# Filler transposes that keep TensorE warm through the routing tail and before the expert tiles, with the per-batch post-attention steps respaced

A Trainium2 kernel in raw Bass, reviewed for correctness before it was run.

## The reference

~~~python
import numpy as np
import jax
import jax.numpy as jnp
def _softmax(x, axis=-1):
    return jax.nn.softmax(x, axis=axis)
def _gelu(x):
    return jax.nn.gelu(x, approximate=True)
def _silu(x):
    return jax.nn.silu(x)
def _sigmoid(x):
    return jax.nn.sigmoid(x)
def _layernorm(x, axis=-1, eps=1e-05):
    m = jnp.mean(x, axis=axis, keepdims=True)
    v = jnp.var(x, axis=axis, keepdims=True)
    return (x - m) / jnp.sqrt(v + eps)
def _scatter_add(tgt, idx, src, axis=0):
    return tgt.at[idx].add(src)
def _segment_sum(src, seg, n):
    return jax.ops.segment_sum(src, seg, n)
kernel_name = 'mk_xattn_ffn_d1_seqx_r8_1e18ba'
def setup_inputs(seed: int=0):
    np.random.seed(seed)
    _w = jnp.asarray
    def _rec_inputs():
        import jax
        import jax.numpy as jnp
        _rk = jax.random.key(seed)
        x = 7.22e-05 + 1 * jax.random.normal(jax.random.fold_in(_rk, 1), (4, 512, 128), jnp.float32)
        _lenS = 512 - jax.random.randint(jax.random.fold_in(_rk, 7), (4,), 0, max(1, 512 // 4) + 1, jnp.int32)
        _lenS2 = 77 - jax.random.randint(jax.random.fold_in(_rk, 8), (4,), 0, max(1, 77 // 4) + 1, jnp.int32)
        _ctx_768P = jax.random.normal(jax.random.fold_in(_rk, 11), (4, 16, 96), jnp.float32)
        _ctx_768c = jax.random.dirichlet(jax.random.fold_in(_rk, 511), 0.3 * jnp.ones((16,), jnp.float32), (4, 77))
        _ctx_768t = jnp.einsum('bsk,bkd->bsd', _ctx_768c, _ctx_768P)
        _ctx_768t = _ctx_768t * jax.lax.rsqrt(jnp.mean(jnp.square(_ctx_768t)) + 1e-12) * 0.953939
        ctx_768 = -0.000191848 + 0.999787 * (_ctx_768t + 0.3 * jax.random.normal(jax.random.fold_in(_rk, 611), (4, 77, 96), jnp.float32))
        return (x, ctx_768)
    x, ctx_768 = _rec_inputs()
    def _L0_xattn_setup():
        import jax, jax.numpy as jnp
        import numpy as np
        N_HEADS = 16
        key = jax.random.key(seed)
        ks = jax.random.split(key, 8)
        b, l, m = (8, 128, 128)
        d_embed, d_cross = (128, 96)
        s_q = 1.0 / np.sqrt(d_embed)
        s_kv = 1.0 / np.sqrt(d_cross)
        return {'x': jax.random.normal(ks[0], (b, l, d_embed), jnp.float32), 'y': jax.random.normal(ks[1], (b, m, d_cross), jnp.float32), 'Wq': jax.random.normal(ks[2], (d_embed, d_embed), jnp.float32) * s_q, 'bq': jax.random.normal(ks[3], (d_embed,), jnp.float32) * 0.01, 'Wkv': jax.random.normal(ks[4], (2 * d_embed, d_cross), jnp.float32) * s_kv, 'bkv': jax.random.normal(ks[5], (2 * d_embed,), jnp.float32) * 0.01, 'Wo': jax.random.normal(ks[6], (d_embed, d_embed), jnp.float32) * s_q, 'bo': jax.random.normal(ks[7], (d_embed,), jnp.float32) * 0.01}
    _L0_xattn_all = _L0_xattn_setup()
    _L0_xattn_in = {k: v for k, v in _L0_xattn_all.items() if k in ('Wq', 'bq', 'Wkv', 'bkv', 'Wo', 'bo')}
    del _L0_xattn_all
    def _L0_ffn_setup():
        import jax, jax.numpy as jnp
        import numpy as np
        B, S, H = (2, 256, 128)
        E, I, K = (8, 512, 2)
        def _moe_forward(x, gate_w, wg, wu, wd):
            b, s, h = x.shape
            x_flat = x.reshape(-1, h)
            logits = x_flat @ gate_w.T
            top_v, top_i = jax.lax.top_k(logits, K)
            probs = jax.nn.softmax(top_v.astype(jnp.float32), axis=-1).astype(logits.dtype)
            one_hot = jax.nn.one_hot(top_i, E, dtype=probs.dtype)
            combine = jnp.einsum('tk,tke->et', probs, one_hot)
            def body(acc, ws):
                wge, wue, wde, we = ws
                hidden = jax.nn.silu(x_flat @ wge.T) * (x_flat @ wue.T)
                return (acc + we[:, None] * (hidden @ wde.T), None)
            out, _ = jax.lax.scan(body, jnp.zeros_like(x_flat), (wg, wu, wd, combine))
            return out.reshape(b, s, h)
        key = jax.random.key(seed)
        ks = jax.random.split(key, 5)
        scale_h = 1.0 / np.sqrt(H)
        scale_i = 1.0 / np.sqrt(I)
        x = jax.random.normal(ks[0], (B, S, H), dtype=jnp.float32)
        gate_w = jax.random.normal(ks[1], (E, H), dtype=jnp.float32) * scale_h
        wg = jax.random.normal(ks[2], (E, I, H), dtype=jnp.float32) * scale_h
        wu = jax.random.normal(ks[3], (E, I, H), dtype=jnp.float32) * scale_h
        wd = jax.random.normal(ks[4], (E, H, I), dtype=jnp.float32) * scale_i
        return {'x': x, 'gate_w': gate_w, 'wg': wg, 'wu': wu, 'wd': wd}
    _L0_ffn_all = _L0_ffn_setup()
    _L0_ffn_in = {k: v for k, v in _L0_ffn_all.items() if k in ('gate_w', 'wg', 'wu', 'wd')}
    del _L0_ffn_all
    return {'x': x, 'ctx_768': ctx_768, 'L0_xattn_Wq': _L0_xattn_in['Wq'], 'L0_xattn_bq': _L0_xattn_in['bq'], 'L0_xattn_Wkv': _L0_xattn_in['Wkv'], 'L0_xattn_bkv': _L0_xattn_in['bkv'], 'L0_xattn_Wo': _L0_xattn_in['Wo'], 'L0_xattn_bo': _L0_xattn_in['bo'], 'L0_ffn_gate_w': _L0_ffn_in['gate_w'], 'L0_ffn_wg': _L0_ffn_in['wg'], 'L0_ffn_wu': _L0_ffn_in['wu'], 'L0_ffn_wd': _L0_ffn_in['wd']}
def reference(x, ctx_768, L0_xattn_Wq, L0_xattn_bq, L0_xattn_Wkv, L0_xattn_bkv, L0_xattn_Wo, L0_xattn_bo, L0_ffn_gate_w, L0_ffn_wg, L0_ffn_wu, L0_ffn_wd):
    import jax
    import jax.numpy as jnp
    def _L0_xattn_ref(x, y, Wq, bq, Wkv, bkv, Wo, bo):
        import jax, jax.numpy as jnp
        import numpy as np
        N_HEADS = 16
        b, l, d = x.shape
        m = y.shape[1]
        h = N_HEADS
        dh = d // h
        q = (jnp.einsum('bld,ed->ble', x, Wq) + bq).reshape(b, l, h, dh)
        kv = (jnp.einsum('bmc,ec->bme', y, Wkv) + bkv).reshape(b, m, h, 2 * dh)
        k, v = (kv[..., :dh], kv[..., dh:])
        scale = 1.0 / jnp.sqrt(jnp.asarray(dh, x.dtype))
        att = jax.nn.softmax(jnp.einsum('blhd,bmhd->blmh', q, k) * scale, axis=2)
        out = jnp.einsum('blmh,bmhd->blhd', att, v).reshape(b, l, d)
        return jnp.einsum('bld,ed->ble', out, Wo) + bo
    def _L0_ffn_ref(x, gate_w, wg, wu, wd):
        import jax, jax.numpy as jnp
        import numpy as np
        B, S, H = (2, 256, 128)
        E, I, K = (8, 512, 2)
        def _moe_forward(x, gate_w, wg, wu, wd):
            b, s, h = x.shape
            x_flat = x.reshape(-1, h)
            logits = x_flat @ gate_w.T
            top_v, top_i = jax.lax.top_k(logits, K)
            probs = jax.nn.softmax(top_v.astype(jnp.float32), axis=-1).astype(logits.dtype)
            one_hot = jax.nn.one_hot(top_i, E, dtype=probs.dtype)
            combine = jnp.einsum('tk,tke->et', probs, one_hot)
            def body(acc, ws):
                wge, wue, wde, we = ws
                hidden = jax.nn.silu(x_flat @ wge.T) * (x_flat @ wue.T)
                return (acc + we[:, None] * (hidden @ wde.T), None)
            out, _ = jax.lax.scan(body, jnp.zeros_like(x_flat), (wg, wu, wd, combine))
            return out.reshape(b, s, h)
        return _moe_forward(x, gate_w, wg, wu, wd)
    x = x + _L0_xattn_ref(_layernorm(x, axis=-1), ctx_768, L0_xattn_Wq, L0_xattn_bq, L0_xattn_Wkv, L0_xattn_bkv, L0_xattn_Wo, L0_xattn_bo)
    x = x + _L0_ffn_ref(_layernorm(x, axis=-1), L0_ffn_gate_w, L0_ffn_wg, L0_ffn_wu, L0_ffn_wd)
    return x
_drawn_inputs = setup_inputs
def setup_inputs(seed=0):
    import zlib
    import numpy as np
    out = dict(_drawn_inputs(seed))
    spreads = {}
    factors = {'L0_xattn_bq': 4.011}
    for name, (base, spread) in spreads.items():
        noise = np.random.default_rng([zlib.crc32(name.encode()), seed]).standard_normal(out[name].shape)
        drawn = base * np.exp(spread * noise) if base else spread * noise
        out[name] = jnp.asarray(drawn.astype(out[name].dtype))
    for name, factor in factors.items():
        out[name] = (out[name] * factor).astype(out[name].dtype)
    return out
~~~

## The kernel before

This version passed the check below.

Parts that the change does not touch are left out, as marked.

~~~python
from contextlib import ExitStack
import concourse.bass as bass
from concourse import mybir
ALU = mybir.AluOpType
ACT = mybir.ActivationFunctionType
F32 = mybir.dt.float32
F32R = mybir.dt.float32r
BF16 = mybir.dt.bfloat16
U32 = mybir.dt.uint32
X = mybir.AxisListType.X
P = 128
B, L, D = 4, 512, 128
LT = L // P
NT = B * LT
M, C = 77, 96
H, DH = 16, 8
G = 4
QD = H // G
E, I, TOPK = 8, 512, 2
IC = I // P
EPS = 1e-5
SCALE = float(DH) ** -0.5
ROW_HI, ROW_LO, ROW_KLO, ROW_MAX = 0, 8, 16, 24
SPAN = B * L + P
TILES = B * L * TOPK // P + E - 1
DUMMY = TILES - B * L * TOPK // P
ROWW = D + 2
RET = B * L * TOPK
LAST = TILES - 1
STAGED = 5
WARM = 24
def xattn_moe(nc, x, ctxT, wq, bq, wk, wv, wo, bo, gateT, wgu, wd, low, out):
    xg = nc.dram_tensor("xg", (E * SPAN + DUMMY * P, ROWW), F32, kind="Internal").ap()
    yr = nc.dram_tensor("yr", (RET + P, D), F32, kind="Internal").ap()
    with ExitStack() as ctx:
        def sb(name, shape, dt=F32):
            return ctx.enter_context(nc.sbuf_tensor(name, shape, dt))
        def sem(name):
            return ctx.enter_context(nc.semaphore(name))
        xb = sb("xb", [P, B, LT, D])
        ctxT_s = sb("ctxT_s", [C + 1, B * M])
        wq_s = sb("wq_s", [D, QD, P])
        bq_s = sb("bq_s", [P, QD])
        wk_s = sb("wk_s", [C + 1, QD, P])
        wv_s = sb("wv_s", [C + 1, D])
        wo_s = sb("wo_s", [D, D])
        bo_s = sb("bo_s", [P, D])
        gateT_s = sb("gateT_s", [D, E])
        wgu_s = sb("wgu_s", [D, STAGED, 2 * I])
        split = sb("split", [P, E, 2, 2 * I], F32R)
        whi, wlo = split[:, :, 0], split[:, :, 1]
        split_words = split[:].rearrange("p e n w -> p (e n w)")
        KS, KS_AT = QD * B * G * M, E * 2 * 2 * I - QD * B * G * M
        wd_s = sb("wd_s", [P, E, IC * D])
        ident = sb("ident", [P, P])
        before = sb("before", [P, P], BF16)
        ones = sb("ones", [P, P], BF16)
        negpow = sb("negpow", [P, LT])
        low_rows = sb("low_rows", [P, 2])
        q_lo, k_lo = low_rows[:, 0:1], low_rows[:, 1:2]
        lane = sb("lane", [P, E])
        ret_row = sb("ret_row", [P, NT, TOPK])
        stat = sb("stat", [P, LT, 6])
        mv1 = sb("mv1", [P, B, LT, 2])
        ve1 = sb("ve1", [P, B, LT])
# ... lines 66 to 69 left out
        Q_AT = 4
# ... lines 71 to 77 left out
        ER = 4
# ... lines 79 to 87 left out
        rstd2 = sb("rstd2", [P, LT])
        xs = sb("xs", [P, NT, TOPK, ROWW])
        xn = xs[:, :, 0, 0:D].rearrange("p (b t) d -> p b t d", b=B)
        yb = xs[:].rearrange("p t k w -> p (t k w)")[:, 0:NT * TOPK * D].rearrange("p (t k d) -> p t k d", k=TOPK, d=D)
        x2T = sb("x2T", [D, L])
        lg = sb("lg", [P, LT, E])
        top = sb("top", [P, LT, 8])
        topi = sb("topi", [P, LT, 8], U32)
        topf = sb("topf", [P, LT, TOPK])
        pick = sb("pick", [P, TOPK, LT, E])
        chosen = sb("chosen", [P, LT, E], BF16)
        gap = sb("gap", [P, LT])
# ... lines 100 to 102 left out
        pos = sb("pos", [P, LT, E])
        posk = sb("posk", [P, TOPK, LT, E])
        rowf = sb("rowf", [P, TOPK, LT])
        row = sb("row", [P, NT, TOPK], U32)
        base = sb("base", [P, E])
        steps128 = sb("steps128", [1, NT])
        tile_no = sb("tile_no", [1, TILES])
        count = sb("count", [1, E])
        more = sb("more", [1, E, NT])
        ntile = sb("ntile", [1, E])
        one8 = sb("one8", [1, E])
# ... lines 114 to 130 left out
        work = [ctx.enter_context(nc.psum_tensor(f"work{n}", [P, 512], F32)) for n in range(3)]
        opv = ctx.enter_context(nc.psum_tensor("opv", [P, 512], F32))
        st = ctx.enter_context(nc.psum_tensor("st", [P, G, 512], F32))
        hT_bank = [opv, work[2]]
        s_x = [sem(f"s_xin{b}") for b in range(B)]
        s_wk = sem("s_wk"); s_wq = sem("s_wq"); s_wvo = sem("s_wvo"); s_wgu = [sem(f"s_wgu{e}") for e in range(E)]; s_wd = sem("s_wd")
        s_id = sem("s_id"); s_cst = sem("s_cst"); s_pool = sem("s_pool")
        s_dve = sem("s_dve")
        s_stat1 = sem("s_stat1"); s_rstd1 = sem("s_rstd1"); s_xn = sem("s_xn"); s_xb = sem("s_xb")
        s_kps = sem("s_kps"); s_kr = sem("s_kr"); s_ksr = sem("s_ksr"); s_kz = sem("s_kz")
        s_ks = sem("s_ks"); s_ks2 = sem("s_ks2")
        s_vps = sem("s_vps"); s_vp = sem("s_vp")
        s_xT = sem("s_xT"); s_xnT = sem("s_xnT")
        s_q = sem("s_q"); s_qt = sem("s_qt"); s_qs = sem("s_qs")
        s_l = sem("s_l"); s_mx = sem("s_mx"); s_nt = sem("s_nt"); s_nmp = sem("s_nmp"); s_nm = sem("s_nm")
        s_nmd = [sem(f"s_nmd{n}") for n in range(2)]
        s_s = sem("s_s"); s_e = sem("s_e"); s_pv = sem("s_pv"); s_osb = sem("s_osb")
        s_ot = sem("s_ot"); s_an = sem("s_an"); s_at = sem("s_at"); s_anT = sem("s_anT")
        s_wo = sem("s_wo"); s_x2 = sem("s_x2"); s_stat2 = sem("s_stat2"); s_rstd2 = sem("s_rstd2")
        s_xs = sem("s_xs"); s_xs1 = sem("s_xs1"); s_x2t = sem("s_x2t"); s_x2T = sem("s_x2T")
        s_g = sem("s_g"); s_lg = sem("s_lg"); s_gap = sem("s_gap"); s_gexp = sem("s_gexp"); s_prob = sem("s_prob")
        s_chosen = sem("s_chosen"); s_rk = sem("s_rk"); s_pos = sem("s_pos"); s_row = sem("s_row")
        s_disp = sem("s_disp"); s_out = sem("s_out")
        s_warm = sem("s_warm"); s_pad = sem("s_pad"); s_padw = sem("s_padw"); s_tab = sem("s_tab")
        s_ld = [sem(f"s_ld{n}") for n in range(2)]
        s_meta = sem("s_meta")
        s_t = sem("s_t"); s_eT = sem("s_eT"); s_elo = sem("s_elo"); s_whi = sem("s_whi"); s_wlo = sem("s_wlo"); s_wlo2 = sem("s_wlo2"); s_gate = sem("s_gate"); s_up = sem("s_up")
        s_silu = sem("s_silu"); s_hid = sem("s_hid"); s_h = sem("s_h"); s_hT = sem("s_hT")
        s_d = sem("s_d"); s_y = sem("s_y")
        s_ret = [sem(f"s_ret{n}") for n in range(2)]
        s_yb = [sem(f"s_yb{n}") for n in range(B)]
        s_fin = sem("s_fin")
        PAIRS, EARLY = H // 2, 3
        split_at = dict(zip((3, 6, 7, 9, B * PAIRS - 6), range(Q_AT + 1)))
        ON_POOL = Q_AT
        def to_scores(b):
            return ([("X", b)] + [("Q", b, i) for i in range(QD)] +
                    [("R", b, lt, i) for lt in range(LT) for i in range(QD)] + [("T", b)])
        def from_values(b):
            return [[("O", b, 1)], [("A", b)], [("W", b)], [("Y", b)], [("G", b)], [("K", b)], [], []]
        steps = [("M", 0), ("KP", 0), ("N", 0), ("KP", 1), ("KB", 0), ("KP", 2), ("KB", 1), ("KP", 3), ("KB", 2)]
        first = to_scores(0)
        steps += first[:2] + [("KB", 3)] + first[2:9] + [("M", 1)] + first[9:13] + [("N", 1)] + first[13:] + [("VP", 0)]
        queue = []
        for n in range(B * PAIRS + 1):
            b, j = divmod(n, PAIRS)
            if n < B * PAIRS:
                steps.append(("S", b, j))
            if n == 0 or (n + EARLY) % PAIRS == 0:
                nxt = (n + EARLY) // PAIRS + 1
                if nxt < B:
                    queue += to_scores(nxt)
            steps += queue[:3]
            queue = queue[3:]
            if n:
                steps.append(("V", (n - 1) // PAIRS, (n - 1) % PAIRS))
            if n in (1, 4):
                steps.append(("M", 2 + n // 4))
            if n in (2, 5):
                steps.append(("N", 2 + n // 4))
            if n in split_at:
                steps.append(("E", split_at[n]))
            if n < B * PAIRS and j == 5:
                steps.append(("O", b, 0))
            if b and n < B * PAIRS:
                steps += from_values(b - 1)[j]
        steps += sum(from_values(B - 1), [])
        late = [("E", e) for e in range(Q_AT + 1, E)]
        reader = {"X": (s_xnT, lambda b: b + 1), "Q": (s_qt, lambda b, i: QD * b + i + 1),
                  "R": (s_mx, lambda b, lt, i: NT * b + QD * lt + i + 1), "T": (s_nm, lambda b: b + 1),
                  "O": (s_an, lambda b, h: 2 * b + h + 1), "A": (s_anT, lambda b: b + 1),
                  "W": (s_x2, lambda b: b + 1), "Y": (s_x2T, lambda b: b + 1),
                  "G": (s_lg, lambda b: b + 1), "K": (s_pos, lambda b: b + 1)}
        uses = [s for s in steps if s[0] in reader]
        turn = {s: n for n, s in enumerate(uses)}
        def claim(eng, s):
            n = turn[s]
            if n >= 3:
                who, value = reader[uses[n - 3][0]]
                eng.wait_ge(who, value(*uses[n - 3][1:]))
            return work[n % 3]
        FIRST, STOP, UNROLL = 6, LAST, 4
        assert (STOP - FIRST) % UNROLL == 0 and UNROLL % 2 == 0
        def pipeline(eng, step):
            for t in range(-1, FIRST):
                step(t, t)
            with eng.Fori(0, (STOP - FIRST) // UNROLL) as i:
                for c in range(UNROLL):
                    step(UNROLL * i + FIRST + c, FIRST + c)
            for t in range(STOP, LAST + 3):
                step(t, t)
        def at_least(eng, s, value):
            if not isinstance(value, int) or value > 0:
                eng.wait_ge(s, value)
        block = ctx.enter_context(nc.Block())
        @block.sync
        def _(sp):
            def load_x(b):
                sp.dma_start(xb[:, b], x[b].rearrange("(t p) d -> p t d", p=P)).then_inc(s_x[b], 16)
            load_x(0)
# ... lines 231 to 236 left out
            for dst, src in ((wv_s, wv), (wo_s, wo), (bo_s, bo), (gateT_s, gateT)):
                sp.dma_start(dst[:], src).then_inc(s_wvo, 16)
            def load_wgu(e):
                sp.dma_start(wgu_s[:, e % STAGED, :], wgu[e]).then_inc(s_wgu[e], 16)
            for e in range(STAGED):
# ... lines 242 to 260 left out
            sp.wait_ge(s_padw, 16 * (E + 1))
            sp.wait_ge(s_disp, 16 * NT * TOPK)
            blocks = xg.rearrange("(n p) w -> n p w", p=P)
            def load(t, c):
                blk = sp.value_load(tile_block[0:1, bass.ds(t, 1)], min_val=0, max_val=E * SPAN // P + DUMMY - 1)
                at_least(sp, s_t, t - 1)
# ... lines 267 to 277 left out
            for b in range(B):
                sp.dma_start(yb[:, LT * b:LT * b + LT].rearrange("p t k d -> p t (k d)"),
                             yr[TOPK * L * b:TOPK * L * (b + 1), :].rearrange("(t p k) d -> p t (k d)", p=P, k=TOPK)).then_inc(s_yb[b], 16)
            for b in range(B):
                sp.wait_ge(s_fin, 2 * b + 2)
                sp.dma_start(out[b].rearrange("(t p) d -> p t d", p=P), x2[:, b]).then_inc(s_out, 16)
            sp.wait_ge(s_out, 16 * B)
        @block.gpsimd
        def _(pool):
            pool.memset(ident[:], 0.0).then_inc(s_pool, 1)
            pool.memset(before[:], 1.0).then_inc(s_pool, 1)
            pool.wait_ge(s_pool, 1)
            pool.affine_select(out=ident[:], in_=ident[:], compare_op=ALU.not_equal, fill=1.0, base=0,
                               pattern=[[-1, P]], channel_multiplier=1).then_inc(s_id, 1)
            pool.memset(negpow[:], -0.5).then_inc(s_pool, 1)
            pool.memset(vp[:], 0.0).then_inc(s_pool, 1)
            done = 4
            def rstd_1(b):
                pool.wait_ge(s_stat1, b + 1)
                pool.tensor_tensor(rstd1[:, b], ve1[:, b], negpow[:], ALU.pow).then_inc(s_rstd1, 1)
# ... lines 298 to 300 left out
            for j in range(2):
                pool.memset(vp[:, :, :, j, :, 16 * j + DH:16 * j + DH + 1], 1.0).then_inc(s_cst, 1)
            pool.affine_select(out=before[:], in_=before[:], compare_op=ALU.is_gt, fill=0.0, base=0,
                               pattern=[[1, P]], channel_multiplier=-1).then_inc(s_cst, 1)
            pool.memset(ones[:], 1.0).then_inc(s_cst, 1)
            pool.iota(lane[:], [[1, E]], base=0, channel_multiplier=0,
                      allow_small_or_imprecise_dtypes=True).then_inc(s_cst, 1)
            pool.iota(head[:], [[SPAN, E]], base=0, channel_multiplier=0,
                      allow_small_or_imprecise_dtypes=True).then_inc(s_cst, 1)
            pool.iota(ret_row[:], [[TOPK * P, NT], [1, TOPK]], base=0, channel_multiplier=TOPK,
                      allow_small_or_imprecise_dtypes=True).then_inc(s_cst, 1)
            rstd_1(1)
# ... lines 313 to 317 left out
            pool.iota(base[:], [[SPAN, E]], base=0, channel_multiplier=0,
                      allow_small_or_imprecise_dtypes=True).then_inc(s_cst, 1)
            pool.iota(steps128[:], [[P, NT]], base=0, channel_multiplier=0,
                      allow_small_or_imprecise_dtypes=True).then_inc(s_cst, 1)
            pool.iota(tile_no[:], [[1, TILES]], base=0, channel_multiplier=0,
# ... lines 323 to 327 left out
                    rstd_1(b)
                pool.wait_ge(s_xn, b + 1)
                pool.tensor_tensor(xb[:, b], xb[:, b], bo_s[:, None, :].to_broadcast([P, LT, D]), ALU.add).then_inc(s_xb, 1)
                for e in ((), (), (0,), range(1, ON_POOL))[b]:
                    pool.wait_ge(s_whi, e + 1)
                    pool.tensor_tensor(wlo[:, e], wgu_s[:, e], whi[:, e].bitcast(F32), ALU.subtract).then_inc(s_wlo, 1)
            for b in range(B):
                pool.wait_ge(s_stat2, b + 1)
                if b:
                    pool.wait_ge(s_xs, b)
                pool.tensor_tensor(rstd2[:], ve2[:], negpow[:], ALU.pow).then_inc(s_rstd2, 1)
                pool.wait_ge(s_xs, b + 1)
                pool.tensor_copy(xs[:, LT * b:LT * b + LT, 1, 0:D], xs[:, LT * b:LT * b + LT, 0, 0:D]).then_inc(s_pool, 1)
                done += 1
                pool.wait_ge(s_pool, done)
                pool.wait_ge(s_prob, b + 1)
                pool.wait_ge(s_row, b + 1)
                for t in range(LT * b, LT * b + LT):
                    for k in range(TOPK):
                        pool.indirect_dma_start(out=xg, out_offset=bass.IndirectOffsetOnAxis(ap=row[:, t, k:k + 1], axis=0),
                                                in_=xs[:, t, k, :], in_offset=None).then_inc(s_disp, 16)
            last_row = pool.to_reg(RET - 1)
            def step(t, c):
                if c >= 2:
                    pool.wait_ge(s_y, t - 1)
                    pool.nop(nofuse=True)
                    pool.indirect_dma_start(out=yr, out_offset=bass.IndirectOffsetOnAxis(ap=ridx[:, c % 2:c % 2 + 1], axis=0),
                                            in_=ysb[:, c % 2, :], in_offset=None,
                                            bounds_check=last_row, oob_is_err=False).then_inc(s_ret[c % 2], 16)
            pipeline(pool, step)
        @block.tensor
        def _(pe):
            pe.wait_ge(s_id, 1)
            for n in range(WARM):
                nc.tensor.transpose(work[0][:, 0:P], ident[:], ident[:])
            for s in steps:
                kind = s[0]
                b = s[1]
                if kind in reader:
                    w = claim(pe, s)
                if kind == "KP":
                    i = s[1]
                    pe.wait_ge(s_wk, 16 * 3)
                    nc.tensor.matmul(st[:, i, 0:B * M], wk_s[:, i, :], ctxT_s[:], start=True, stop=True).then_inc(s_kps, 1)
                elif kind == "VP":
                    pe.wait_ge(s_wvo, 16 * 4)
                    for n in range(B):
                        last = nc.tensor.matmul(opv[0:M, D * n:D * n + D], ctxT_s[:, M * n:M * n + M], wv_s[:], start=True, stop=True)
                    last.then_inc(s_vps, 1)
                elif kind == "X":
                    pe.wait_ge(s_xn, b + 1)
                    for t in range(LT):
                        last = nc.tensor.transpose(w[:, P * t:P * t + P], xn[:, b, t, :], ident[:])
                    last.then_inc(s_xT, 1)
                elif kind == "Q":
                    i = s[2]
                    pe.wait_ge(s_xnT, b + 1)
                    pe.wait_ge(s_wq, 16 * 2)
                    nc.tensor.matmul(w[:], wq_s[:, i, :], xnT[:, b % 2, :], start=True, stop=True).then_inc(s_q, 1)
                elif kind == "R":
                    lt, i = s[2], s[3]
                    pe.wait_ge(s_qs, QD * b + i + 1)
                    if b == 0:
                        pe.wait_ge(s_ks, 2 * (i + 1))
                        pe.wait_ge(s_ks2, 2 * (i + 1))
                    nc.tensor.matmul(w[:, 0:G * M], qs[b % 2][:, i, P * lt:P * lt + P],
                                     ks[:, i, b].rearrange("p g m -> p (g m)"), start=True, stop=True).then_inc(s_l, 1)
                elif kind == "T":
                    pe.wait_ge(s_nmp, b + 1)
                    for t in range(LT):
                        last = nc.tensor.transpose(w[0:2 * H, P * t:P * t + P],
                                                   nmp[:, b % 2, t].bitcast(F32).rearrange("p a h -> p (a h)"), ident[:])
                    last.then_inc(s_nt, 1)
                elif kind == "S":
                    n = PAIRS * b + s[2]
                    i = s[2] // 2
                    pe.wait_ge(s_nmd[b % 2], 32 * (b // 2 + 1))
                    if n >= 2:
                        pe.wait_ge(s_e, n - 1)
                    for g in range(2 * (n % 2), 2 * (n % 2) + 2):
                        last = nc.tensor.matmul(st[0:M, g, :], ks[:, i, b, g, :], qs[b % 2][:, i, :], start=True, stop=True)
                    last.then_inc(s_s, 1)
                elif kind == "V":
                    n = PAIRS * b + s[2]
                    i = s[2] // 2
                    pe.wait_ge(s_vp, 1)
                    if s[2] % (PAIRS // 2) == 0 and n:
                        pe.wait_ge(s_osb, n // (PAIRS // 2))
                    pe.wait_ge(s_e, n + 1)
                    for g in range(2 * (n % 2), 2 * (n % 2) + 2):
                        last = nc.tensor.matmul(opv[32 * g:32 * g + 32, :], vp[:, b, i // 2, i % 2, g, :],
                                                ex[:, n % ER, g % 2, :], start=(i % 2 == 0), stop=(i % 2 == 1),
                                                tile_position=(0, 32 * g))
                    last.then_inc(s_pv, 1)
                elif kind == "O":
                    hf = s[2]
                    pe.wait_ge(s_osb, 2 * b + hf + 1)
                    for t in range(LT):
                        last = nc.tensor.transpose(w[:, P * t:P * t + P], osb[:, hf, P * t:P * t + P], ident[:])
                    last.then_inc(s_ot, 1)
                elif kind == "A":
                    pe.wait_ge(s_an, 2 * (b + 1))
                    for t in range(LT):
                        last = nc.tensor.transpose(w[:, P * t:P * t + P],
                                                   an[:, t].rearrange("p a b d -> p (a b d)"), ident[:])
                    last.then_inc(s_at, 1)
                elif kind == "W":
                    pe.wait_ge(s_anT, b + 1)
                    for t in range(LT):
                        last = nc.tensor.matmul(w[:, P * t:P * t + P], anT[:, P * t:P * t + P], wo_s[:], start=True, stop=True)
                    last.then_inc(s_wo, 1)
                elif kind == "Y":
                    pe.wait_ge(s_xs, b + 1)
                    for t in range(LT):
                        last = nc.tensor.transpose(w[:, P * t:P * t + P], xs[:, LT * b + t, 0, 0:D], ident[:])
                    last.then_inc(s_x2t, 1)
                elif kind == "G":
                    pe.wait_ge(s_x2T, b + 1)
                    for t in range(LT):
                        last = nc.tensor.matmul(w[:, E * t:E * t + E], x2T[:, P * t:P * t + P], gateT_s[:], start=True, stop=True)
                    last.then_inc(s_g, 1)
                elif kind == "K":
                    pe.wait_ge(s_chosen, b + 1)
                    pe.wait_ge(s_cst, 11)
                    nc.tensor.matmul(w[:, 0:LT * E], before[:], chosen[:].rearrange("p t e -> p (t e)"), start=True, stop=False)
                    for t in range(LT - 1):
                        nc.tensor.matmul(w[:, E * (t + 1):LT * E], ones[:],
                                         chosen[:, t:t + 1, :].to_broadcast([P, LT - 1 - t, E]),
                                         start=False, stop=(t == LT - 2))
                    for t in range(LT):
                        last = nc.tensor.matmul(w[:, LT * E:LT * E + E], ones[:], chosen[:, t, :],
                                                start=(t == 0), stop=(t == LT - 1))
                    last.then_inc(s_rk, 1)
            pe.wait_ge(s_e, PAIRS * B)
            pe.wait_ge(s_osb, 2 * B)
            pe.wait_ge(s_pos, B)
            pe.wait_ge(s_wd, 16 * E)
            pe.wait_ge(s_wlo, ON_POOL)
            pe.wait_ge(s_wlo2, E - ON_POOL)
            pe.wait_ge(s_tab, 1)
            down_expert = [pe.alloc_register(f"down_expert{n}") for n in range(2)]
            expert = {}
            def step(t, c):
                if 0 <= c <= LAST:
                    e = pe.value_load(tile_expert[0:1, bass.ds(t, 1)], min_val=0, max_val=E - 1)
                    expert[c] = e
                    pe.wait_ge(s_elo, t + 1)
                    for n, done in ((0, s_gate), (1, s_up)):
                        whi_e, wlo_e = (w[:, bass.ds(e, 1), I * n:I * n + I].rearrange("p a n -> p (a n)") for w in (whi, wlo))
                        nc.tensor.matmul(st[:, 2 * n + c % 2, :], ehi[:, c % 2, :], whi_e, start=True, stop=False)
                        nc.tensor.matmul(st[:, 2 * n + c % 2, :], ehi[:, c % 2, :], wlo_e, start=False, stop=False)
                        nc.tensor.matmul(st[:, 2 * n + c % 2, :], elo[:, c % 2, :], whi_e, start=False, stop=True).then_inc(done, 1)
                if c + 1 <= LAST:
                    pe.wait_ge(s_ld[(c + 1) % 2], 8 * (t + 1 - (c + 1) % 2) + 16)
                    nc.tensor.transpose(work[0][:, 0:P], xt[:, (c + 1) % 2, 0:D], ident[:]).then_inc(s_t, 1)
                if 1 <= c <= LAST + 1:
                    pe.wait_ge(s_hid, t)
                    for n in range(IC):
                        last = nc.tensor.transpose(hT_bank[(c + 1) % 2][:, P * n:P * n + P], hid[:, (c + 1) % 2, P * n:P * n + P], ident[:])
                    last.then_inc(s_h, 1)
                if c >= 2:
                    if isinstance(t, int) and STOP <= c < STOP + 2:
                        down_e = pe.value_load(tile_expert[0:1, t - 2:t - 1], min_val=0, max_val=E - 1)
                    elif not isinstance(t, int) and c < FIRST + 2:
                        down_e = bass.RuntimeValue.of_register_unchecked(down_expert[c % 2], min_val=0, max_val=E - 1)
                    else:
                        down_e = expert[c - 2]
                    pe.wait_ge(s_hT, t - 1)
                    at_least(pe, s_y, t - 2)
                    for n in range(IC):
                        last = nc.tensor.matmul(work[1][:, 0:D], hT[:, c % 2, P * n:P * n + P],
                                                wd_s[:, bass.ds(down_e, 1), D * n:D * n + D].rearrange("p a n -> p (a n)"),
                                                start=(n == 0), stop=(n == IC - 1))
                    last.then_inc(s_d, 1)
# ... lines 502 to 504 left out
        @block.scalar
        def _(act):
            def high_part(e):
                act.wait_ge(s_wgu[e], 16)
                if e == 0:
                    act.wait_ge(s_ks, 2 * QD)
                    act.wait_ge(s_ks2, 2 * QD)
                elif e == Q_AT:
                    act.wait_ge(s_s, PAIRS * (B - 1))
                elif e > Q_AT:
                    act.wait_ge(s_s, PAIRS * B)
                nc.scalar.copy(whi[:, e], wgu_s[:, e % STAGED]).then_inc(s_whi, 1)
            for s in steps:
                kind = s[0]
                b = s[1]
                w = work[turn[s] % 3] if s in turn else None
                if kind == "KP":
                    i = s[1]
                    act.wait_ge(s_kps, i + 1)
                    nc.scalar.copy(kr[:, i, :], st[:, i, 0:B * M]).then_inc(s_kr, 1)
                elif kind == "KB":
                    i = s[1]
# ... lines 527 to 559 left out
                elif kind == "S":
                    n = PAIRS * b + s[2]
                    act.wait_ge(s_s, n + 1)
                    if n >= ER:
                        act.wait_ge(s_pv, n - ER + 1)
                    nc.scalar.activation(ex[:, n % ER], st[0:M, 2 * (n % 2):2 * (n % 2) + 2, :], ACT.Exp, scale=SCALE).then_inc(s_e, 1)
                elif kind == "V" and s[2] % (PAIRS // 2) == PAIRS // 2 - 1:
                    hf = s[2] // (PAIRS // 2)
                    act.wait_ge(s_pv, PAIRS * b + s[2] + 1)
                    if b:
                        act.wait_ge(s_ot, 2 * (b - 1) + hf + 1)
# ... lines 571 to 589 left out
            for e in range(1, E, 2):
                at = act.value_load(pad_at[0:1, e:e + 1], min_val=e * SPAN, max_val=e * SPAN + B * L)
                act.dma_start(xg[bass.ds(at, P), :], padrow[:]).then_inc(s_padw, 16)
            def step(t, c):
                if 0 <= c <= LAST:
                    act.wait_ge(s_gate, t + 1)
                    at_least(act, s_hid, t - 1)
                    nc.scalar.activation(sg[:, c % 2, :], st[:, c % 2, :], ACT.Silu).then_inc(s_silu, 1)
                if c + 1 <= LAST:
                    act.wait_ge(s_t, t + 2)
                    at_least(act, s_up, t)
                    nc.scalar.copy(ehi[:, (c + 1) % 2, :], work[0][:, 0:P]).then_inc(s_eT, 1)
                if 1 <= c <= LAST + 1:
                    act.wait_ge(s_h, t)
# ... lines 604 to 607 left out
        def _(dve):
            chain = [0]
            def link(ins):
                chain[0] += 1
                ins.then_inc(s_dve, 1)
                dve.wait_ge(s_dve, chain[0])
            V = nc.vector
            def stats1(b):
                dve.wait_ge(s_x[b], 16)
                for t in range(LT):
# ... lines 618 to 622 left out
                V.tensor_scalar(ve1[:, b], mv1[:, b, :, 1], EPS, None, ALU.add).then_inc(s_stat1, 1)
            def norm1(b):
                dve.wait_ge(s_stat1, b + 1)
                dve.wait_ge(s_rstd1, b + 1)
# ... lines 627 to 629 left out
                ins.then_inc(s_xn, 1)
            def low_part(e):
                dve.wait_ge(s_whi, e + 1)
                V.tensor_tensor(wlo[:, e], wgu_s[:, e % STAGED], whi[:, e].bitcast(F32), ALU.subtract).then_inc(s_wlo2, 1)
            for i in range(QD):
                V.memset(ks[:, i].rearrange("p b g m -> p (b g m)").bitcast(F32), 0.0).then_inc(s_kz, 1)
            for s in steps:
                kind = s[0]
                b = s[1]
                w = work[turn[s] % 3] if s in turn else None
                if kind == "M":
                    stats1(b)
                elif kind == "N":
                    norm1(b)
                elif kind == "E" and b >= ON_POOL:
                    low_part(b)
                elif kind == "KP":
                    i = s[1]
                    dve.wait_ge(s_kr, i + 1)
                    dve.wait_ge(s_wk, 16 * 3)
                    V.scalar_tensor_tensor(kr[:, i, :], kr[:, i, :].bitcast(F32), k_lo, st[:, i, 0:B * M],
                                           ALU.mult, ALU.add).then_inc(s_ksr, 1)
                elif kind == "KB":
# ... lines 653 to 658 left out
                elif kind == "Q":
                    n = QD * b + s[2]
                    dve.wait_ge(s_qt, n + 1)
                    if b >= 2:
                        dve.wait_ge(s_s, PAIRS * (b - 2) + 2 * s[2] + 2)
                    V.scalar_tensor_tensor(qs[b % 2][:, s[2], :], qr[:, n % 2, :].bitcast(F32), q_lo,
                                           qt[:, n % 2, :], ALU.mult, ALU.add).then_inc(s_qs, 1)
                elif kind == "R":
                    lt, i = s[2], s[3]
                    n = NT * b + QD * lt + i
                    dve.wait_ge(s_l, n + 1)
                    V.tensor_reduce(nmx[:, b % 2, lt, :, i], w[:, 0:G * M].rearrange("p (g m) -> p g m", g=G),
                                    X, ALU.max, negate=True).then_inc(s_mx, 1)
                elif kind == "T":
                    m = nmx[:, b % 2].rearrange("p t g i -> p t (g i)")
                    dve.wait_ge(s_mx, NT * (b + 1))
                    link(V.tensor_copy(nmp[:, b % 2, :, 0], m))
                    V.tensor_tensor(nmp[:, b % 2, :, 1], m, nmp[:, b % 2, :, 0].bitcast(F32), ALU.subtract).then_inc(s_nmp, 1)
                elif kind == "O":
                    hf = s[2]
                    dve.wait_ge(s_ot, 2 * b + hf + 1)
                    if b and hf == 0:
                        dve.wait_ge(s_at, b)
                    o = w[:].rearrange("p (t h c) -> p t h c", t=LT, h=2 * G)
# ... lines 683 to 706 left out
                elif kind == "G":
# ... lines 708 to 720 left out
                    link(ins)
                    link(V.tensor_copy(topf[:], topi[:, :, 0:TOPK]))
                    for k in range(TOPK):
                        ins = V.tensor_tensor(pick[:, k], topf[:, :, k:k + 1].to_broadcast([P, LT, E]),
                                              lane[:, None, :].to_broadcast([P, LT, E]), ALU.is_equal)
# ... lines 726 to 733 left out
                elif kind == "K":
# ... lines 735 to 738 left out
                    V.tensor_tensor(head[:], head[:], w[:, LT * E:LT * E + E], ALU.add).then_inc(s_pos, 1)
                    for k in range(TOPK):
                        ins = V.tensor_tensor(posk[:, k], pick[:, k], pos[:], ALU.mult)
                    link(ins)
                    for k in range(TOPK):
                        ins = V.tensor_reduce(rowf[:, k], posk[:, k], X, ALU.add)
                    link(ins)
                    V.tensor_copy(row[:, tb, :], rowf[:].rearrange("p k t -> p t k")).then_inc(s_row, 1)
            link(V.tensor_tensor(count[:], head[0:1, :], base[0:1, :], ALU.subtract))
            link(V.tensor_tensor(more[:], count[:, :, None].to_broadcast([1, E, NT]),
                                 steps128[:, None, :].to_broadcast([1, E, NT]), ALU.is_gt))
# ... lines 750 to 760 left out
            for s in late:
                low_part(s[1])
            def step(t, c):
                if c + 1 <= LAST:
                    dve.wait_ge(s_eT, t + 2)
                    at_least(dve, s_up, t)
                    V.tensor_tensor(elo[:, (c + 1) % 2, :], work[0][:, 0:P], ehi[:, (c + 1) % 2, :].bitcast(F32), ALU.subtract).then_inc(s_elo, 1)
                if 0 <= c <= LAST:
                    dve.wait_ge(s_silu, t + 1)
                    dve.wait_ge(s_up, t + 1)
                    at_least(dve, s_h, t - 1)
                    V.tensor_tensor(hid[:, c % 2, :], st[:, 2 + c % 2, :], sg[:, c % 2, :], ALU.mult).then_inc(s_hid, 1)
                if c >= 2:
                    dve.wait_ge(s_d, t - 1)
                    at_least(dve, s_ret[c % 2], 8 * (t - 2 - c % 2))
                    dve.wait_ge(s_meta, t - 1)
                    V.tensor_copy(ridx[:, c % 2:c % 2 + 1], meta[:, bass.ds(t - 2, 1), 1])
                    V.tensor_scalar(ysb[:, c % 2, :], work[1][:, 0:D], meta[:, bass.ds(t - 2, 1), 0], None, ALU.mult).then_inc(s_y, 1)
                if c + 1 <= LAST:
                    dve.wait_ge(s_ld[(c + 1) % 2], 8 * (t + 1 - (c + 1) % 2) + 16)
                    V.tensor_copy(meta[:, bass.ds(t + 1, 1), :].rearrange("p a w -> p (a w)"), xt[:, (c + 1) % 2, D:D + 2]).then_inc(s_meta, 1)
            pipeline(dve, step)
            for b in range(B):
                dve.wait_ge(s_yb[b], 16)
                for k in range(TOPK):
                    V.tensor_tensor(x2[:, b], x2[:, b], yb[:, LT * b:LT * b + LT, k, :], ALU.add).then_inc(s_fin, 1)
                    dve.wait_ge(s_fin, 2 * b + k + 1)
def _layout(inputs):
    import numpy as np
    f = np.float32
# ... lines 791 to 827 left out
def kernel(**inputs):
# ... lines 829 to 832 left out
    args = {n: nc.dram_tensor(n + "_dram", a.shape, F32, kind="ExternalInput").ap() for n, a in arrays.items()}
    out = nc.dram_tensor("out_dram", (B, L, D), F32, kind="ExternalOutput").ap()
# ... lines 835 to 838 left out
~~~

## The change

TensorE idles while the last batch goes through its post-attention chain and while the routed rows are dispatched, so its clock drops before the expert tiles start. The change issues throw-away identity transposes into an idle score bank in those gaps, and starts the last group of them when the dispatch is nearly finished. It also moves the output transposes of each batch into the next batch and spreads the later steps, so that each step's inputs are ready when TensorE reaches it. The results should not change.

~~~diff
--- before.py
+++ after.py
@@ -28,8 +28,10 @@
 RET = B * L * TOPK
 LAST = TILES - 1
 STAGED = 5
 WARM = 24
+FILL = {"A": 8, "W": 6, "Y": 34, "G": 6, "K": 14}
+FILL_TILES = 40
 def xattn_moe(nc, x, ctxT, wq, bq, wk, wv, wo, bo, gateT, wgu, wd, low, out):
     xg = nc.dram_tensor("xg", (E * SPAN + DUMMY * P, ROWW), F32, kind="Internal").ap()
     yr = nc.dram_tensor("yr", (RET + P, D), F32, kind="Internal").ap()
     with ExitStack() as ctx:
@@ -166,9 +168,9 @@
         def to_scores(b):
             return ([("X", b)] + [("Q", b, i) for i in range(QD)] +
                     [("R", b, lt, i) for lt in range(LT) for i in range(QD)] + [("T", b)])
         def from_values(b):
-            return [[("O", b, 1)], [("A", b)], [("W", b)], [("Y", b)], [("G", b)], [("K", b)], [], []]
+            return [[("O", b, 0)], [("O", b, 1)], [("A", b)], [("W", b)], [], [("Y", b)], [("G", b)], [("K", b)]]
         steps = [("M", 0), ("KP", 0), ("N", 0), ("KP", 1), ("KB", 0), ("KP", 2), ("KB", 1), ("KP", 3), ("KB", 2)]
         first = to_scores(0)
         steps += first[:2] + [("KB", 3)] + first[2:9] + [("M", 1)] + first[9:13] + [("N", 1)] + first[13:] + [("VP", 0)]
         queue = []
@@ -189,13 +191,12 @@
             if n in (2, 5):
                 steps.append(("N", 2 + n // 4))
             if n in split_at:
                 steps.append(("E", split_at[n]))
-            if n < B * PAIRS and j == 5:
-                steps.append(("O", b, 0))
             if b and n < B * PAIRS:
                 steps += from_values(b - 1)[j]
-        steps += sum(from_values(B - 1), [])
+        for s in sum(from_values(B - 1), []):
+            steps += [("F", FILL.get(s[0], 0)), s]
         late = [("E", e) for e in range(Q_AT + 1, E)]
         reader = {"X": (s_xnT, lambda b: b + 1), "Q": (s_qt, lambda b, i: QD * b + i + 1),
                   "R": (s_mx, lambda b, lt, i: NT * b + QD * lt + i + 1), "T": (s_nm, lambda b: b + 1),
                   "O": (s_an, lambda b, h: 2 * b + h + 1), "A": (s_anT, lambda b: b + 1),
@@ -357,16 +358,20 @@
             pipeline(pool, step)
         @block.tensor
         def _(pe):
             pe.wait_ge(s_id, 1)
-            for n in range(WARM):
-                nc.tensor.transpose(work[0][:, 0:P], ident[:], ident[:])
+            def fill(count):
+                for n in range(count):
+                    nc.tensor.transpose(st[:, 3, 0:P], ident[:], ident[:])
+            fill(WARM)
             for s in steps:
                 kind = s[0]
                 b = s[1]
                 if kind in reader:
                     w = claim(pe, s)
-                if kind == "KP":
+                if kind == "F":
+                    fill(s[1])
+                elif kind == "KP":
                     i = s[1]
                     pe.wait_ge(s_wk, 16 * 3)
                     nc.tensor.matmul(st[:, i, 0:B * M], wk_s[:, i, :], ctxT_s[:], start=True, stop=True).then_inc(s_kps, 1)
                 elif kind == "VP":
@@ -464,8 +469,10 @@
             pe.wait_ge(s_wd, 16 * E)
             pe.wait_ge(s_wlo, ON_POOL)
             pe.wait_ge(s_wlo2, E - ON_POOL)
             pe.wait_ge(s_tab, 1)
+            pe.wait_ge(s_disp, 16 * (NT * TOPK - 5))
+            fill(FILL_TILES)
             down_expert = [pe.alloc_register(f"down_expert{n}") for n in range(2)]
             expert = {}
             def step(t, c):
                 if 0 <= c <= LAST:
~~~

## The check

The check is the build for the chip, then a run in the instruction-level simulator with its race detector on. The run must end, and the outputs must be finite and agree with the reference within bounds. The ways it can end:

A. it passes
B. a data race: two accesses to the same memory (SBUF, PSUM or DRAM) that nothing orders, a PSUM bank conflict among them
C. a semaphore race: a wait that different increments can meet, or an increment or clear that is not ordered with a wait and can change what the wait sees
D. deadlock or hang: instructions wait on each other for ever, whether the build finds the cycle, the simulator stops, or the run times out
E. NaN or inf turns up in an output or on the way
F. wrong values: finite, but they differ from the reference by more than the check allows
G. a read of memory that was never written or still holds another tile's data, or an access out of bounds
H. the build refuses the kernel: no space, an operand or instruction that the hardware rules do not allow, or a check of the builder such as low-precision accumulation
I. the chip stops the program with an error

## The review, before the run

**Filler destination, `st[:, 3, 0:P]`.** Bank 3 of `st` has three other users: the `KP` step with i=3, odd-numbered `S` steps, and the up projection of odd tiles.
- The `WARM` fills come before every `KP` in TensorE program order. The `KP` matmul then overwrites with `start=True`. The old fills into `work[0]` had the same same-engine write-after-write with `X`.
- The tail fills follow `V` of n=31, which executes `pe.wait_ge(s_e, n + 1)`, that is `s_e >= 32`. The last `Exp` has therefore finished reading banks 2 and 3.
- `fill(FILL_TILES)` runs before any tile matmul. Tile 1 rewrites bank 3 with `start=True`.
- No other engine reads `st` in these windows, so there is no bank conflict and no stale value. `ident` is covered by `pe.wait_ge(s_id, 1)`.

**The "F" steps.** They are not in `reader`, so `uses`, `turn` and `claim` ignore them. No visible ScalarE or VectorE branch matches "F", and `s in turn` guards the lookup. A count of 0 emits nothing. The parameter `count` shadows the tile only inside `fill`.

**Respaced steps.**
- `O(b,0)` moves from slot 5 of batch b to slot 0 of batch b+1, after `V(b,7)`.
- ScalarE refills `osb` half 0 at `V(b+1,3)`, slot 4, behind `s_ot >= 2*b+1`. That is met by slot 0.
- Half 1 is refilled at the next `V(·,7)`, and `O(b,1)` ran in slot 1.
- `V` waits `s_osb >= n // 4`. ScalarE supplies that from earlier `V` steps, so no cycle appears.
- `an` is held by `s_at >= b`. `A(b-1)` is in slot 2 of batch b, well before `O(b,0)`.
- The order A, W, Y, G, K is unchanged, so `anT`, `x2T`, `chosen` and `ve2` are reused in the same sequence.
- Pool finishes dispatch b after `K(b)` in slot 7. It then serves `W(b+1)` in slot 3 of the following batch.
- `claim` is rebuilt from the new step list, and each kind's counts stay monotonic.

**The new semaphore wait.** This place deserves the least trust:

`pe.wait_ge(s_disp, 16 * (NT * TOPK - 5))`

- NT*TOPK = 32 scatters, each `.then_inc(s_disp, 16)`, total 512. The new wait asks for 432.
- Pool never waits on `s_disp` between scatters. The eight of the last batch are issued back to back, and earlier ones may also still be open.
- Nothing says which 27 of the 32 have completed at 432. It need not even be 27 whole transfers: by the Trainium skill's "DMA: Bandwidth & Descriptors", each of the sixteen engines adds its own +1, and an intermediate value does not identify what has landed.
- The page also says that sharing a queue does not order DMA completions.
- The only earlier reader, `sp.wait_ge(s_disp, 16 * NT * TOPK)`, asks for the full total, which has one meaning.

The rest of the visible kernel avoids this shape.
- `s_x`, `s_wgu` and `s_yb` have one semaphore per transfer.
- `s_ld`, `s_ret` and `s_nmd` alternate by parity, so that each wait covers everything issued so far.
- `s_wk`, `s_wq`, `s_wvo`, `s_wd` and `s_padw` are waited on at a multiple that looks like their whole total.

The new wait guards no data. Only throw-away transposes follow it, and the tile loads are still held by the sync engine's full wait. The values should therefore be right. A detector that checks whether a wait has a unique set of satisfying increments should still object. It would stay silent only if it treats one Pool queue as completing in order.

**Hang, build, numerics.** 432 is below 512, and Pool does not wait on anything after this point on TensorE before it issues the scatters, so the wait is met. The slice `st[:, 3, 0:P]` is a legal fp32 128×128 output in one bank. Nothing numeric changes.

Chances: A 33%, B 4%, C 55%, D 3%, E 1%, F 1%, G 1%, H 2%, I 0%.

Forecast: C

## The result

The version failed with a semaphore race.

~~~text
SemaphoreRace: PE (I-1397) waits for semaphore $169 s_disp >= 432, which can be met by Pool (I-329) (incremented it to 16), Pool (I-332) (incremented it to 32), Pool (I-335) (incremented it to 48), Pool (I-338) (incremented it to 64), Pool (I-341) (incremented it to 80), Pool (I-344) (incremented it to 96), Pool (I-347) (incremented it to 112), Pool (I-350) (incremented it to 128), Pool (I-361) (incremented it to 144), Pool (I-364) (incremented it to 160), Pool (I-367) (incremented it to 176), Pool (I-370) (incremented it to 192), Pool (I-373) (incremented it to 208), Pool (I-376) (incremented it to 224), Pool (I-379) (incremented it to 240), Pool (I-382) (incremented it to 256), Pool (I-393) (incremented it to 272), Pool (I-396) (incremented it to 288), Pool (I-399) (incremented it to 304), Pool (I-402) (incremented it to 320), Pool (I-405) (incremented it to 336), Pool (I-408) (incremented it to 352), Pool (I-411) (incremented it to 368), Pool (I-414) (incremented it to 384), Pool (I-425) (incremented it to 400), Pool (I-428) (incremented it to 416), Pool (I-431) (incremented it to 432) and also by Pool (I-344) (incremented it to 96), Pool (I-347) (incremented it to 112), Pool (I-350) (incremented it to 128), Pool (I-361) (incremented it to 144), Pool (I-364) (incremented it to [cut]
~~~

## The repair

A later version passed the same check. Against the failing version:

~~~diff
--- before.py
+++ after.py
@@ -464,19 +464,19 @@
                                                 start=(t == 0), stop=(t == LT - 1))
                     last.then_inc(s_rk, 1)
             pe.wait_ge(s_e, PAIRS * B)
             pe.wait_ge(s_osb, 2 * B)
             pe.wait_ge(s_pos, B)
             pe.wait_ge(s_wd, 16 * E)
             pe.wait_ge(s_wlo, ON_POOL)
             pe.wait_ge(s_wlo2, E - ON_POOL)
             pe.wait_ge(s_tab, 1)
-            pe.wait_ge(s_disp, 16 * (NT * TOPK - 5))
+            pe.wait_ge(s_padw, 16 * (E + 1))
             fill(FILL_TILES)
             down_expert = [pe.alloc_register(f"down_expert{n}") for n in range(2)]
             expert = {}
             def step(t, c):
                 if 0 <= c <= LAST:
                     e = pe.value_load(tile_expert[0:1, bass.ds(t, 1)], min_val=0, max_val=E - 1)
                     expert[c] = e
                     pe.wait_ge(s_elo, t + 1)
                     for n, done in ((0, s_gate), (1, s_up)):
~~~

## Why

**The fault.** The faulting line is the new wait in the TensorE block, after the step loop and just before `fill(FILL_TILES)`:

`pe.wait_ge(s_disp, 16 * (NT * TOPK - 5))`

With B=4 and LT=4, NT is 16. NT * TOPK is then 32, and the wait asks for 16 * 27 = 432.

The semaphore is raised in one visible place, Pool's dispatch loop. Each of the 32 `pool.indirect_dma_start(out=xg, ...)` calls ends in `.then_inc(s_disp, 16)`, so the total is 512. The wait therefore asks for 27 of the 32 increments.

Nothing says which 27. Inside the loop Pool waits on `s_stat2`, `s_xs`, `s_pool`, `s_prob` and `s_row`. Those say that the rows and indices are ready, not that an earlier scatter has finished. Pool never waits on `s_disp` between scatters, so all 32 may be in flight together and may finish in any order.

**How the message arises.** The tool lists two sets of increments that meet the wait.
- The first runs from I-329 (to 16) to I-431 (to 432). That is 27 increments in issue order: three batches of eight (16 to 128, 144 to 256, 272 to 384), then the first three of the last batch (400, 416, 432).
- The second begins at I-344, which in issue order takes the semaphore to 96, so it skips the first five. The printed text is cut before its end. 32 − 5 = 27, so the last 27 scatters fit, but the end of that list is not visible.

Two different sets meet one wait. When the wait passes, nothing definite is known to have finished.

The older reader of the same semaphore, `sp.wait_ge(s_disp, 16 * NT * TOPK)`, asks for 512. Only all 32 increments can give that, so it was sound in the version before.

**The repair.** One line changes. The partial wait becomes `pe.wait_ge(s_padw, 16 * (E + 1))`, which asks for 144 on the padding semaphore. The sync engine already waits for that same value before it loads tiles. Part of the code that raises `s_padw` is left out; the visible loop accounts for four of the increments. The passing run and the matching sync wait support 144 being the full total.

This is a cure rather than a silencing. The wait that several sets could meet is gone, and no other partial wait on `s_disp` is visible. It does change the trigger: the last fillers now wait for the padding writes to be complete, not for the dispatch to be nearly complete.

The fillers right after the wait are throw-away transposes, and the tile steps behind them have waits of their own (`s_ld`, `s_elo`), so the wait guards no data. Deleting it, or waiting for the full `16 * NT * TOPK`, should also remove the race; neither was run.

**What is not involved.** The `FILL` table, the "F" steps, the filler target `st[:, 3, 0:P]`, `FILL_TILES` and the respaced `from_values` all remain in the version that passed. They have no part in this failure.

**What the evidence leaves open.** It does not show the effect of the new trigger on timing, or whether the fillers still cover the intended gap.

## On a chip

Nothing in the printed code suggests wrong results on a chip: the wait is there to time throw-away transposes, the tile steps behind it have waits of their own, 432 is below the total of 512, and the sync engine still waits for all 512 before it loads tiles. The fillers would merely start at a point that varies with completion order, since the Trainium skill's "DMA: Bandwidth & Descriptors" says that an intermediate value does not tell which bytes have landed. No chip run is shown.

## The review in hindsight

The review was right, and named the failing line. The deciding step was to compute 432 against 512 and then ask which scatters the value stands for: "Nothing says which 27 of the 32 have completed at 432." It closed the escape by noting that "Pool never waits on `s_disp` between scatters" and by contrasting the full-total wait on the sync engine.

It also separated the harm from the objection, saying that the wait "guards no data" while a detector should still object. Its remaining doubt was that the detector might treat "one Pool queue as completing in order". The message settles that: the second set leaves out the first five scatters, so queue order is not taken as completion order.

## What to carry to other kernels

When several DMAs in flight raise one semaphore, wait for the total of everything that may have been issued by then, or give each transfer its own semaphore. With no wait between the increments, a wait for "all but a few" has no definite meaning, even when all the DMAs come from one queue. This holds also for a wait that serves only timing and guards no data: the race detector rejected it here all the same. When a wait is added on an existing semaphore, compare its value with that semaphore's total and look for a wait between the increments.
